# Expert-output epilogue: per-half bias add in the Vector engine's `result`, and the wait order before the Pool engine's accumulating scatter

A Trainium2 kernel in raw Bass, reviewed for correctness before it was run.

## The reference

~~~python
import numpy as np
import jax
import jax.numpy as jnp
def _softmax(x, axis=-1):
    return jax.nn.softmax(x, axis=axis)
def _gelu(x):
    return jax.nn.gelu(x, approximate=True)
def _silu(x):
    return jax.nn.silu(x)
def _sigmoid(x):
    return jax.nn.sigmoid(x)
def _layernorm(x, axis=-1, eps=1e-05):
    m = jnp.mean(x, axis=axis, keepdims=True)
    v = jnp.var(x, axis=axis, keepdims=True)
    return (x - m) / jnp.sqrt(v + eps)
def _scatter_add(tgt, idx, src, axis=0):
    return tgt.at[idx].add(src)
def _segment_sum(src, seg, n):
    return jax.ops.segment_sum(src, seg, n)
kernel_name = 'mk_adaln_d1_jaxref_r4_f00bca'
def setup_inputs(seed: int=0):
    np.random.seed(seed)
    _w = jnp.asarray
    def _L0_attn_setup():
        import jax, jax.numpy as jnp
        import numpy as np
        EPS = 1e-08
        def _combine(c1, c2):
            a1, b1 = c1
            a2, b2 = c2
            return (a1 * a2, a2 * b1 + b2)
        key = jax.random.key(seed)
        ks = jax.random.split(key, 5)
        B, S, D = (4, 512, 256)
        H = 2 * D
        x = jax.random.normal(ks[0], (B, S, D), dtype=jnp.float32)
        rms_scale = jnp.ones((D,), dtype=jnp.float32)
        split_scale = jax.random.uniform(ks[1], (D,), dtype=jnp.float32)
        W_K = jax.random.normal(ks[2], (D, H), dtype=jnp.float32) * D ** (-0.5)
        W_ugg = jax.random.normal(ks[3], (D, 3 * H), dtype=jnp.float32) * D ** (-0.5)
        W_out = jax.random.normal(ks[4], (H, D), dtype=jnp.float32) * H ** (-0.5)
        return {'x': x, 'rms_scale': rms_scale, 'split_scale': split_scale, 'W_K': W_K, 'W_ugg': W_ugg, 'W_out': W_out}
    _L0_attn_in = _L0_attn_setup()
    def _L0_ffn_setup():
        import jax, jax.numpy as jnp
        import numpy as np
        N_EMBED = 256
        FFN_HIDDEN = 1024
        NUM_EXPERTS = 8
        TOP_K = 2
        key = jax.random.key(seed)
        ks = jax.random.split(key, 8)
        d, f, E = (N_EMBED, FFN_HIDDEN, NUM_EXPERTS)
        s_d = 1.0 / np.sqrt(d)
        s_f = 1.0 / np.sqrt(f)
        return {'x': jax.random.normal(ks[0], (2, 512, d), dtype=jnp.float32), 'Wg': jax.random.uniform(ks[1], (d, E), jnp.float32, -s_d, s_d), 'bg': jax.random.uniform(ks[2], (E,), jnp.float32, -s_d, s_d), 'W1': jax.random.uniform(ks[3], (E, d, f), jnp.float32, -s_d, s_d), 'b1': jax.random.uniform(ks[4], (E, f), jnp.float32, -s_d, s_d), 'W2': jax.random.uniform(ks[5], (E, f, d), jnp.float32, -s_f, s_f), 'b2': jax.random.uniform(ks[6], (E, d), jnp.float32, -s_f, s_f)}
    _L0_ffn_in = _L0_ffn_setup()
    _L0_c = _w((lambda *s: np.random.randn(*s).astype(np.float32) * 0.05)(4, 256))
    _L0_wmod = _w((lambda *s: np.random.randn(*s).astype(np.float32) * 0.05)(256, 6 * 256) * 256 ** (-0.5))
    _d = {'L0_attn_x': _L0_attn_in['x'], 'L0_attn_rms_scale': _L0_attn_in['rms_scale'], 'L0_attn_split_scale': _L0_attn_in['split_scale'], 'L0_attn_W_K': _L0_attn_in['W_K'], 'L0_attn_W_ugg': _L0_attn_in['W_ugg'], 'L0_attn_W_out': _L0_attn_in['W_out'], 'L0_ffn_Wg': _L0_ffn_in['Wg'], 'L0_ffn_bg': _L0_ffn_in['bg'], 'L0_ffn_W1': _L0_ffn_in['W1'], 'L0_ffn_b1': _L0_ffn_in['b1'], 'L0_ffn_W2': _L0_ffn_in['W2'], 'L0_ffn_b2': _L0_ffn_in['b2'], 'L0_c': _L0_c, 'L0_wmod': _L0_wmod}
    _x0 = _d['L0_attn_x']
    _d['L0_attn_x'] = jax.random.normal(jax.random.fold_in(jax.random.key(seed), 1), (4, 1024, 256), dtype=_x0.dtype)
    del _x0
    return _d
def reference(L0_attn_x, L0_attn_rms_scale, L0_attn_split_scale, L0_attn_W_K, L0_attn_W_ugg, L0_attn_W_out, L0_ffn_Wg, L0_ffn_bg, L0_ffn_W1, L0_ffn_b1, L0_ffn_W2, L0_ffn_b2, L0_c, L0_wmod):
    def _L0_attn_ref(x, rms_scale, split_scale, W_K, W_ugg, W_out):
        import jax, jax.numpy as jnp
        import numpy as np
        EPS = 1e-08
        def _combine(c1, c2):
            a1, b1 = c1
            a2, b2 = c2
            return (a1 * a2, a2 * b1 + b2)
        B, S, D = x.shape
        residual = x
        norm = jnp.linalg.norm(x, axis=-1, keepdims=True) * D ** (-0.5)
        xn = rms_scale * x / (norm + EPS) * split_scale
        K = jax.nn.sigmoid(xn @ W_K)
        u, g_in, g_out = jnp.split(xn @ W_ugg, 3, axis=-1)
        u = u * jax.nn.sigmoid(g_in) * (1.0 - K)
        g_out = jax.nn.sigmoid(g_out)
        Kshift = jnp.concatenate([jnp.zeros_like(K[:, :1]), K[:, :-1]], axis=1)
        _, outputs = jax.lax.associative_scan(_combine, (Kshift, u), axis=1)
        y = outputs * g_out @ W_out
        return y + residual
    def _L0_ffn_ref(x, Wg, bg, W1, b1, W2, b2):
        import jax, jax.numpy as jnp
        import numpy as np
        N_EMBED = 256
        FFN_HIDDEN = 1024
        NUM_EXPERTS = 8
        TOP_K = 2
        gate_scores = jax.nn.softmax(x @ Wg + bg, axis=-1)
        topk_scores, topk_idx = jax.lax.top_k(gate_scores, TOP_K)
        topk_scores = topk_scores / (jnp.sum(topk_scores, axis=-1, keepdims=True) + 1e-08)
        onehot = jax.nn.one_hot(topk_idx, NUM_EXPERTS, dtype=x.dtype)
        combine_w = jnp.einsum('bsk,bske->bse', topk_scores, onehot)
        output = jnp.zeros_like(x)
        for e in range(NUM_EXPERTS):
            h = jax.nn.gelu(x @ W1[e] + b1[e])
            y = h @ W2[e] + b2[e]
            output = output + y * combine_w[..., e:e + 1]
        return output
    x = L0_attn_x
    mod = (_silu(L0_c) @ L0_wmod).reshape(L0_c.shape[0], 6, 1, -1)
    sa, ca, ga, sb, cb, gb = (mod[:, 0], mod[:, 1], mod[:, 2], mod[:, 3], mod[:, 4], mod[:, 5])
    ga = (2 * (ga >= 0) - 1) * jnp.maximum(jnp.abs(ga), 0.25)
    gb = (2 * (gb >= 0) - 1) * jnp.maximum(jnp.abs(gb), 0.25)
    h = _layernorm(x, axis=-1) * (1 + ca) + sa
    x = x + ga * _L0_attn_ref(h, L0_attn_rms_scale, L0_attn_split_scale, L0_attn_W_K, L0_attn_W_ugg, L0_attn_W_out)
    h = _layernorm(x, axis=-1) * (1 + cb) + sb
    x = x + gb * _L0_ffn_ref(h, L0_ffn_Wg, L0_ffn_bg, L0_ffn_W1, L0_ffn_b1, L0_ffn_W2, L0_ffn_b2)
    return x
_drawn_inputs = setup_inputs
def setup_inputs(seed=0):
    import zlib
    import numpy as np
    out = dict(_drawn_inputs(seed))
    spreads = {'L0_attn_rms_scale': (1.0, 0.6)}
    factors = {'L0_attn_split_scale': 4.433,
     'L0_attn_W_K': 8.0,
     'L0_ffn_bg': 8.0,
     'L0_ffn_b1': 25.42,
     'L0_ffn_b2': 8.0}
    for name, (base, spread) in spreads.items():
        noise = np.random.default_rng([zlib.crc32(name.encode()), seed]).standard_normal(out[name].shape)
        drawn = base * np.exp(spread * noise) if base else spread * noise
        out[name] = jnp.asarray(drawn.astype(out[name].dtype))
    for name, factor in factors.items():
        out[name] = (out[name] * factor).astype(out[name].dtype)
    return out
~~~

## The kernel before

This version passed the check below.

Parts that the change does not touch are left out, as marked.

~~~python
from contextlib import ExitStack
import concourse.bass as bass
from concourse import mybir
F32 = mybir.dt.float32
F32R = mybir.dt.float32r
BF16 = mybir.dt.bfloat16
I32 = mybir.dt.int32
ALU = mybir.AluOpType
ACT = mybir.ActivationFunctionType
AX = mybir.AxisListType.X
D = 256
H = 512
E = 8
FF = 1024
NF = FF // 128
T = 512
TE = 256
MW = 8
DW = D + MW
NG = 8
NB = 4
TOK = NG * T
CAP = TOK
MAGIC = 0x5F3759DF
NE0, NE = 5, 8
SPARE = E * CAP + E * 256
SENT = 16 * 8
KINDS = (("k_ready", 0), ("in_gated", 2), ("scanned", 1), ("o_gated", 3))
X_LOADED = ("x_loaded0", "x_loaded1", "x_loaded2")
SEMAPHORES = (
# ... lines 31 to 41 left out
    "raw_loaded0", "raw_loaded1", "split_high1", "split_high2", "split_low1", "split_low2", "rows_loaded",
    "rows_turned", "rows_high", "rows_low", "layer1_done", "gelu_done", "hidden_low", "layer2_done", "y_taken",
    "y_ready", "y_sent0", "y_sent1", "dve_a", "dve_b", "dve_c", "dve_d", "act_own", "pool_own",
)
def build(nc, x, rms, split, W_K, W_ugg, W_out, Wg, bg, W1, b1, W2, b2, c, wmod, out):
    x_rows = x.rearrange("b s d -> (b s) d")
    out_rows = out.rearrange("b s d -> (b s) d")
    Xd = nc.dram_tensor("disp_x", (SPARE + 128, DW), F32, kind="Internal").ap()
    Xm = Xd.rearrange("r (q c) -> (r q) c", c=MW)
    modd = nc.dram_tensor("mod_rows", (NB, 6 * D), F32, kind="Internal").ap()
    def rows(t, g):
        return t[g * T:(g + 1) * T, :].rearrange("(j p) d -> p j d", p=128)
    with ExitStack() as ctx:
        def sb(stack, name, shape, dt=F32):
            return stack.enter_context(nc.sbuf_tensor(name, shape, dt))
# ... lines 57 to 109 left out
        tp = [ctx.enter_context(nc.psum_tensor(f"tp{i}", [128, 512], F32)) for i in range(2)]
        mm = [ctx.enter_context(nc.psum_tensor(f"mm{i}", [128, 512], F32)) for i in range(4)]
        yb = [ctx.enter_context(nc.psum_tensor(f"yb{i}", [128, 512], F32)) for i in range(2)]
# ... lines 113 to 122 left out
        SH, SL = [None, None], [None, None]
# ... lines 124 to 140 left out
        with ExitStack() as mixing:
            WH = sb(mixing, "WH", [128, 2, 2048], F32R)
            WL = sb(mixing, "WL", [128, 2, 2048], F32R)
# ... lines 144 to 156 left out
        SL[1] = sb(ctx, "SL1", [128, 4096], F32R)
        hl = sb(ctx, "hl", [128, NF, TE], F32R)
        hh = sb(ctx, "hh", [128, NF, TE], F32R)
        ysb = sb(ctx, "ysb", [128, 2, D])
        ytmp = sb(ctx, "ytmp", [128, 2, D])
        x2f = x2b[:, :, :, :].rearrange("p a j d -> p (a j d)")
        b2b = x2f.rearrange("p (e d) -> p e d", e=E)
# ... lines 164 to 179 left out
        S = {name: ctx.enter_context(nc.semaphore("s_" + name)) for name in SEMAPHORES}
        own = {"dve_a": 0, "dve_b": 0, "dve_c": 0, "act_own": 0, "pool_own": 0}
        def past(e, name, n):
            if n > 0:
                e.wait_ge(S[name], n)
        def bc(ap, j):
            return ap.unsqueeze(1).to_broadcast([128, j, ap.shape[-1]])
        def link(e, ins, name):
# ... lines 188 to 287 left out
        def sp_program(e):
# ... lines 289 to 292 left out
            def load_w2(n):
                raw = wraw[n % 2]
                e.dma_start(raw[:, 2048:4096].rearrange("p (c n) -> p c n", c=NF),
                            W2[n].rearrange("(c p) n -> p c n", p=128)).then_inc(S[f"raw_loaded{n % 2}"], 16)
            e.dma_start(xb[0][:, :, :], rows(x_rows, 0)).then_inc(S["x_loaded0"], 16)
# ... lines 298 to 414 left out
            for n in range(E):
                if n == 1:
                    e.wait_ge(S["pads_done"], 1)
                if n:
                    e.reg_load(r_last, nmint[0:1, n:n + 1])
                    e.reg_mov(r_pos, r_late[1] if n == 1 else 0)
                def tile(first, parts):
                    due("rows_turned", 1)
                    due("meta_copied", 1)
# ... lines 424 to 436 left out
        def pool_program(e):
# ... lines 438 to 475 left out
            e.tensor_copy(iof[:, 0:196], ioi[:, 0:196]).then_inc(S["iota_made"], 1)
            def token_columns():
                e.wait_ge(S["mod_made"], 5)
                e.wait_ge(S["pads_zeroed"], 16 * (E + 2))
                e.memset(h2all[:, :, D + 6:D + 8], 0.0).then_inc(S["meta_made"], 1)
                e.iota(h2all[:, :, D + 4].bitcast(I32), [[128, 4 * NG]], base=0, channel_multiplier=1)\
                    .then_inc(S["meta_made"], 1)
                e.iota(h2all[:, :, D + 5].rearrange("p (b t) -> p b t", b=NB).bitcast(I32), [[6, NB], [0, 8]], base=5,
                       channel_multiplier=0).then_inc(S["meta_made"], 1)
            def beside(g, hc):
                e.wait_ge(S["u_gated"], 4 * g + hc + 1)
            def ln1_modulate(g):
                b = g // 2
                if b == 0:
                    e.wait_ge(S["mod0_copied"], 2)
                else:
                    e.wait_ge(S[f"mod_loaded{b % 3}"], 16 * (b // 3 + 1))
                e.wait_ge(S["x_scaled"], g + 1)
                hg = hb[g % 4][:, :, :]
                link(e, e.tensor_tensor(hg, hg, bc(mod(b, 1), 4), ALU.mult), "pool_own")
                if g >= 2:
                    beside(g - 2, 2)
                e.tensor_tensor(hg, hg, bc(mod(b, 0), 4), ALU.add).then_inc(S["h_ready"], 1)
            def gate_wout(b):
                e.wait_ge(S["wout_loaded"], 16)
                e.wait_ge(S[f"mod_loaded{b % 3}"], 16 * (b // 3 + 1))
                past(e, "projected", 8 * (b - 1))
                e.tensor_tensor(wog[b % 2][:, :, :], wo[:, :, :], bc(mod(b, 2), 4), ALU.mult)\
                    .then_inc(S["wout_gated"], 1)
            def gate_h(g):
                b = g // 2
                e.wait_ge(S[f"mod_loaded{b % 3}"], 16 * (b // 3 + 1))
                e.wait_ge(S["xn_ready"], g + 1)
                e.wait_ge(S[X_LOADED[g % 3]], 16 * (g // 3 + 1))
                hg = hb[g % 4][:, :, :]
                link(e, e.tensor_tensor(hg, hg, bc(mod(b, 2), 4), ALU.mult), "pool_own")
                e.tensor_tensor(hg, hg, xb[g % 3][:, :, :], ALU.add).then_inc(S["hx_ready"], 1)
            def ln2_modulate(g):
                b = g // 2
                e.wait_ge(S["x2_scaled"], g + 1)
                hv = h2all[:, 4 * g:4 * g + 4, 0:D]
                link(e, e.tensor_tensor(hv, hv, bc(mod(b, 4), 4), ALU.mult), "pool_own")
                if g + 1 < NG - 1:
                    beside(g + 1, 3)
                e.tensor_tensor(hv, hv, bc(mod(b, 3), 4), ALU.add).then_inc(S["h2_ready"], 1)
            def ln2_modulate_half(half):
                g = NG - 1
                b = g // 2
                e.wait_ge(S["x2_scaled_last"], half + 1)
                for j in range(4 * g + 2 * half, 4 * g + 2 * half + 2):
                    hv = h2all[:, j, 0:D]
                    link(e, e.tensor_tensor(hv, hv, mod(b, 4), ALU.mult), "pool_own")
                    i = e.tensor_tensor(hv, hv, mod(b, 3), ALU.add)
                i.then_inc(S["h2_ready_last"], 1)
            def send(g, half):
                for n in range(4 * half, 4 * half + 4):
                    send_one(g, n)
            def send_one(g, n):
                name = "sent0" if g < 4 else "sent4" if g == 4 else "sent5" if g == 5 else "sent6"
                e.wait_ge(S["places_ready"], g + 1)
                e.wait_ge(S["weights_ready"], g + 1)
                e.wait_ge(S["pads_sent0"], 32)
                e.wait_ge(S["pads_zeroed"], 16 * (E + 2))
                j = 4 * g + n // 2
                e.indirect_dma_start(out=Xd, out_offset=bass.IndirectOffsetOnAxis(ap=pos[:, n % 2, j:j + 1], axis=0),
                                     in_=h2all[:, j, :], in_offset=None).then_inc(S[name], 16)
            for g in range(NG):
                if g == 0:
                    gate_wout(0)
                    ln1_modulate(1)
                beside(g, 0)
                gate_h(g)
                if g == 1:
                    token_columns()
                if g >= 3:
                    send(g - 3, 1)
                beside(g, 1)
                if g == NG - 1:
                    split_low(e, 0, 4)
                    split_low(e, 0, 5)
                if g + 2 < NG:
                    ln1_modulate(g + 2)
                if g >= 1:
                    ln2_modulate(g - 1)
                if g % 2 == 1 and g + 1 < NG:
                    gate_wout(g // 2 + 1)
                if g == 2:
                    e.wait_ge(S["pad_places"], 1)
                    e.wait_ge(S["pads_zeroed"], 16 * (E + 2))
                    pads_put(e, 0)
                if 2 <= g < NG - 1:
                    send(g - 2, 0)
            g = NG - 1
            due, grow, to_registers = counter(e, "pool", ("y_ready", "meta_copied", "y_sent0", "y_sent1", "gb_loaded"))
            def gather():
                due("meta_copied", 1)
                for j in range(2):
                    e.indirect_dma_start(out=gbr[:, j, :], out_offset=None, in_=modd.rearrange("b (n d) -> (b n) d", d=D),
                                         in_offset=bass.IndirectOffsetOnAxis(ap=xm[:, j, 5:6].bitcast(I32), axis=0))\
                        .then_inc(S["gb_loaded"], 16)
            def add(j):
                e.indirect_dma_start(out=out_rows, out_offset=bass.IndirectOffsetOnAxis(ap=tokb[:, j:j + 1], axis=0),
                                     in_=ysb[:, j, :], in_offset=None, compute_op=ALU.add)\
                    .then_inc(S["y_sent1" if j else "y_sent0"], 16)
            def add_first():
                due("y_ready", 1)
                due("y_sent0")
                due("y_sent1")
                add(0)
            def add_second():
                due("y_sent0", 16)
                add(1)
                grow("y_sent1", 16)
            e.wait_ge(S["main_done"], 16 * (NG - 1))
            gather()
            for n in range(8):
                e.wait_ge(S["gelu_done"], n)
                send_one(g - 2, n)
            late = iter([(g - 1, n) for n in range(8)] + [(g, n) for n in range(8)])
            def next_send():
                for g_, n in late:
                    send_one(g_, n)
                    return
            for i in range(NE):
                if i == 0:
                    e.wait_ge(S["x2_stored0"], 16 * (NG // 2))
                    e.wait_ge(S["x2_stored1"], 16 * (NG // 2))
                if i >= 2:
                    next_send()
                add_first()
                if i == 0:
                    ln2_modulate_half(0)
                    ln2_modulate_half(1)
                if i >= 2:
                    next_send()
                due("y_ready", 1)
                gather()
                if i >= 2:
                    next_send()
                add_second()
                if i >= 1:
                    next_send()
            e.wait_ge(S["pad_places"], 2)
            e.wait_ge(S["few_ready"], 1)
            r_few = e.alloc_register("pool_few")
            e.reg_load(r_few, few[0:1, 0:1])
            with e.If_ne(r_few, 0):
                for n in range(1, E):
                    pads_put(e, n)
                e.wait_ge(S["pads_sent1"], 32 * (E - 1))
            e.sem_inc(S["pads_done"], 1)
            e.wait_ge(S["counts_ready"], 2)
            ks = counts_of(e)
            to_registers()
            for n in range(E):
                def tile(first, parts):
                    if first and n + 1 < E:
                        e.wait_ge(S["split_low1"], 4 * (n + 2))
                        e.wait_ge(S["split_low2"], 4 * (n + 1) + 1)
                        for q in range(5, 8):
                            split_low(e, n + 1, q)
                    add_first()
                    if parts == 2:
                        due("y_ready", 1)
                    gather()
                    if parts == 2:
                        add_second()
                    else:
                        grow("y_sent0", 16)
                if n:
                    tile(True, 2)
                more_tiles(e, ks, n, tile)
            due("gb_loaded", 32)
            due("y_sent0")
            due("y_sent1")
        def act_program(e):
            due, grow, to_registers = counter(e, "act", ("layer1_done", "layer2_done", "rows_turned"))
            def weights_high(part, k):
                cols = kinds_of(part)
                e.wait_ge(S[("wk_loaded", "wugg_loaded")[part]], 16)
                e.wait_ge(S["scale_made"], 1)
                e.activation(WH[:, k, cols], wat[:, k, cols], ACT.Copy, scale=sv[:, k:k + 1]).then_inc(S["w_high"], 1)
            def mod_rows(n):
                e.wait_ge(S["mod_made"], n + 3)
                e.activation(modr[:, n * 512:(n + 1) * 512], mm[n][0:NB, :], ACT.Copy).then_inc(S["mod_copied"], 1)
            def ln1_scale(g):
                e.wait_ge(S["x_stats"], g + 1)
                past(e, "x2_ready", g - 3)
                for j in range(4):
                    i = e.activation(hb[g % 4][:, j, :], xb[g % 3][:, j, :], ACT.Identity,
                                     scale=rsn[:, g % 2, 0, j:j + 1], bias=rsn[:, g % 2, 1, j:j + 1])
                i.then_inc(S["x_scaled"], 1)
            def ln1_square(g):
                e.wait_ge(S["h_ready"], g + 1)
                past(e, "rms_ready", g - 1)
                past(e, "h_squared", g)
                for j in range(4):
                    i = e.activation(sqj[:, j, :], hb[g % 4][:, j, :], ACT.Square, accum_out=ss[:, g % 2, j:j + 1])
                i.then_inc(S["h_squared"], 1)
            def ln1_xn(g):
                e.wait_ge(S["rms_ready"], g + 1)
                past(e, "xn_turned", 2 * g)
                for j in range(4):
                    i = e.activation(xnb[:, j, :], hb[g % 4][:, j, :], ACT.Copy, scale=rin[:, g % 2, j:j + 1])
                i.then_inc(S["xn_ready"], 1)
            def xn_high(g):
                for k in range(2):
                    e.wait_ge(S["xn_turned"], 2 * g + k + 1)
                    past(e, "main_done", 16 * (g - 1))
                    e.activation(xh[g % 2][:, k, :], tp[k][:, :], ACT.Copy).then_inc(S["xn_high"], 1)
            def gates_in(g, hc):
                n = 4 * g + hc
                past(e, "scanned", n - 3)
                past(e, "k_ready", n - 3)
# ... lines 690 to 760 left out
            for g in range(NG):
# ... lines 762 to 803 left out
                if g == NG - 2:
                    e.wait_ge(S["wout_gated"], NB)
                    for q in range(4):
                        split_high(e, 0, q)
            def gelu(n, f, parts):
                c_ = slice(0, 128 * parts)
                due("layer1_done", 1)
                due("layer2_done", 1)
                bias = vT[:, n * NF + f:n * NF + f + 1]
                e.activation(hh[:, f, c_], mm[f % 4][:, c_], ACT.Gelu_apprx_tanh, bias=bias)
                e.activation(mm[f % 4][:, c_], mm[f % 4][:, c_], ACT.Gelu_apprx_tanh, bias=bias)\
# ... lines 815 to 820 left out
            for i in range(NE):
                for f in range(NF):
                    gelu(early(i), f, 2)
                    if i == 0 and f == 1:
# ... lines 825 to 851 left out
            for n in range(E):
                def tile(first, parts):
                    for f in range(NF):
                        gelu(n, f, parts)
                        if first and n + 1 < E and f >= 4:
                            split_high(e, n + 1, f)
# ... lines 858 to 861 left out
        def pe_program(e):
            due, grow, to_registers = counter(e, "pe", ("hidden_low", "y_taken", "rows_loaded", "rows_low"))
            def main_part(g, hc, part):
                n = 4 * g + hc
# ... lines 866 to 891 left out
            def project(g, hc):
# ... lines 893 to 897 left out
                for j in range(4):
                    i = e.matmul(yb[j // 2][:, (j % 2) * D:(j % 2 + 1) * D], og[:, n % 2, j * 128:(j + 1) * 128],
                                 wog[(g // 2) % 2][:, hc, :], start=(hc == 0 and j % 2 == 0), stop=(hc == 3),
                                 skip_group_check=True)
# ... lines 902 to 932 left out
            def rank(g):
# ... lines 934 to 939 left out
                for q in range(1, 4):
                    e.matmul(o[:, E * q:4 * E], ones[:, :], flat[:, 0:E * (4 - q)], start=False, stop=False,
                             skip_group_check=True)
                i = e.matmul(o, ones[:, :], bc(csum[:, :], 4), start=False, stop=True, skip_group_check=True)
                if g in (NG - 3, NG - 2):
                    i = e.matmul(at_base(g), ones[:, :], csum[:, :], start=True, stop=True, skip_group_check=True)
# ... lines 946 to 956 left out
            def layer1(n, f):
# ... lines 958 to 964 left out
                i.then_inc(S["layer1_done"], 1)
            def layer2(n, f, parts):
                w2h, w2l = (t[n % 2][:, 2048:4096].rearrange("p (c n) -> p c n", c=NF) for t in (SH, SL))
                if f >= 4:
                    due("hidden_low", 1)
                for j in range(parts):
                    for t, (a, b) in enumerate(((hh, w2h), (hh, w2l), (hl, w2h))):
                        i = e.matmul(yb[0][:, j * D:(j + 1) * D], a[:, f, j * 128:(j + 1) * 128], b[:, f, :],
                                     start=(f == 0 and j == 0 and t == 0), stop=(f == NF - 1 and t == 2),
                                     skip_group_check=True)
                i.then_inc(S["layer2_done"], 1)
            e.wait_ge(S["const_made"], 6)
            e.wait_ge(S["vec_loaded"], 64)
            e.transpose(tp[0][:, 0:76], vrow[:, :], ident[0:76, 0:76]).then_inc(S["vec_turned"], 1)
            e.wait_ge(S["c_silu"], 1)
            e.wait_ge(S["wmod_loaded"], 16)
            for to, c0 in ((mm[3], D), (yb[0], 0)):
                for k in range(2):
                    i = e.matmul(to[:, 0:D], scT[:, k, 0:1].to_broadcast([128, 128]), wmod_sb[:, k, c0:c0 + D],
# ... lines 984 to 1019 left out
            g = NG - 1
            e.sem_inc(S["layer2_done"], NF)
            e.wait_ge(S["split_low1"], 4)
            for i in range(NE):
# ... lines 1024 to 1026 left out
                due("rows_low", 1)
                for f in range(NF):
                    if i == 0 and f < 4:
                        emptied, _ = KINDS[f]
# ... lines 1031 to 1050 left out
                    if f >= 4:
                        if f == 4 and i:
                            due("y_taken", 1)
                        layer2(n, f - 4, 2)
                layer2(n, NF - 4, 2)
                turn()
                for f in range(NF - 3, NF):
                    layer2(n, f, 2)
            e.wait_ge(S["counts_ready"], 2)
            ks = counts_of(e)
            to_registers()
            for n in range(E):
                if n:
                    split_done(e, n)
                def tile(first, parts):
                    due("rows_low", 1)
                    lag = 4 if parts == 2 else 6
                    for f in range(NF):
                        layer1(n, f)
                        if f == lag:
                            due("y_taken", 1)
                        if f >= lag:
                            layer2(n, f - lag, parts)
                    layer2(n, NF - lag, parts)
                    turn()
                    for f in range(NF - lag + 1, NF):
                        layer2(n, f, parts)
                if n:
                    tile(True, 2)
                more_tiles(e, ks, n, tile)
        def dve_program(e):
            due, grow, to_registers = counter(e, "dve", ("gelu_done", "rows_high", "layer2_done", "y_taken", "y_sent0", "y_sent1",
                                                         "rows_loaded", "gb_loaded", "dve_d"))
            def rsqrt(v, y, a):
# ... lines 1085 to 1162 left out
            def add_y(g):
# ... lines 1164 to 1169 left out
                for j in range(4):
                    i = e.scalar_tensor_tensor(x2b[:, g % 2, j, :], hb[g % 4][:, j, :], 1.0,
                                               yb[j // 2][:, (j % 2) * D:(j % 2 + 1) * D], ALU.mult, ALU.subtract,
                                               accum_out=sm2[:, 0, j:j + 1])
                i.then_inc(S["x2_ready"], 1)
# ... lines 1175 to 1184 left out
            def top2(g):
# ... lines 1186 to 1195 left out
                yield from lk(e, e.tensor_tensor(Lg[:, :, :], at_logits(g).rearrange("p (j e) -> p j e", j=4),
                                                 bc(bgb[:, :], 4), ALU.add), "dve_b")
                yield from lk(e, e.tensor_reduce(m1, Lg[:, :, :], AX, ALU.max), "dve_b")
                yield from first(Lg[:, :, :], m1, sel1)
# ... lines 1200 to 1272 left out
                x_, v = prex[:, 2, :, :], prex[:, 3, :, :]
                link(e, e.tensor_tensor(x_, rt[:, 2, 0:2, :], tq.unsqueeze(2).to_broadcast([128, 2, E]), ALU.subtract),
                     "dve_a")
                link(e, e.tensor_tensor(v, x_, ebase[:, 0:2, :], ALU.is_ge), "dve_a")
                link(e, e.scalar_tensor_tensor(v, selb[:, 0:2, :], 0.5, v, ALU.is_lt, ALU.mult), "dve_a")
                pads_go(0, 1)
            def pads_where():
                a, x_, v = (prex[:, q, :, :] for q in (0, 2, 3))
                link(e, e.tensor_tensor(a, ebase[:, 0:2, :], bc(nf[:, 0, :], 2), ALU.add), "dve_a")
                link(e, e.tensor_tensor(a, x_, a, ALU.is_ge), "dve_a")
                link(e, e.tensor_tensor(v, v, a, ALU.mult), "dve_a")
                pads_go(1, E)
            def counts():
                yield from lk(e, e.tensor_scalar(nf[:, 1, :], nf[:, 0, :], -128.0, None, ALU.add), "dve_a")
                e.tensor_scalar(nmint[:, :], nf[:, 1, :], 0.0, None, ALU.max).then_inc(S["counts_ready"], 1)
                yield
                yield from lk(e, e.tensor_reduce(kf3[:, 2:3], nf[:, 1, :], AX, ALU.min), "dve_a")
                e.tensor_scalar(few[:, :], kf3[:, 2:3], 0.0, None, ALU.is_lt).then_inc(S["few_ready"], 1)
                yield
            def tile_counts():
                e.tensor_scalar(less[:, 0:1], bounds[:, 5:6], float(TE), None, ALU.subtract)
                yield
                yield from lk(e, e.tensor_scalar(less[:, 1:2], bounds[:, 9:10], float(CAP), None, ALU.subtract), "dve_a")
                yield from lk(e, e.tensor_tensor(nf[:, :, 0:2], nf[:, :, 0:2], bc(less[:, :], 2), ALU.subtract), "dve_a")
                yield from lk(e, e.tensor_tensor(ncmp[:, :, :, :], nf[:, :, :].unsqueeze(3).to_broadcast([128, 2, E, 14]),
                                                 thr.unsqueeze(1).to_broadcast([128, 2, E, 14]), ALU.is_gt), "dve_a")
                yield from lk(e, e.tensor_reduce(kf2[:, :, :], ncmp[:, :, :, :], AX, ALU.add), "dve_a")
                yield from lk(e, e.scalar_tensor_tensor(kf2[:, 0, :], kf2[:, 0, :], 2.0, kf2[:, 1, :], ALU.add, ALU.add), "dve_a")
                yield from lk(e, e.tensor_tensor(kf2[:, 0, :], kf2[:, 0, :], iof[:, 196:204], ALU.mult), "dve_a")
                yield from lk(e, e.tensor_reduce(kf3[:, 0:2], kf2[:, 0, :].rearrange("p (h i) -> p h i", h=2), AX, ALU.add), "dve_a")
                e.tensor_copy(kpk[:, :], kf3[:, 0:2]).then_inc(S["counts_ready"], 1)
                yield
            weave(ln1_stats(0))
            e.wait_ge(S["mod_made"], 1)
            e.tensor_scalar(mb[:, 0, D:2 * D], mm[3][:, 0:D], 1.0, None, ALU.add).then_inc(S["mod0_copied"], 1)
            e.wait_ge(S["mod_made"], 2)
            e.tensor_copy(mb[:, 0, 0:D], yb[0][:, 0:D]).then_inc(S["mod0_copied"], 1)
            e.wait_ge(S["mod0_copied"], 2)
            e.wait_ge(S["x_scaled"], 1)
            link(e, e.tensor_tensor(hb[0][:, :, :], hb[0][:, :, :], bc(mod(0, 1), 4), ALU.mult), "dve_a")
            e.tensor_tensor(hb[0][:, :, :], hb[0][:, :, :], bc(mod(0, 0), 4), ALU.add).then_inc(S["h_ready"], 1)
            weights_low(0, 0)
            weights_low(0, 1)
            weave(ln1_norm(0))
            weights_low(1, 0)
            weights_low(1, 1)
            xn_low(0)
            for g in range(NG):
                if g == 0:
                    mod_guards()
                    weave(ln1_stats(1))
                elif g + 2 < NG:
                    weave(ln1_stats(g + 2), ln1_norm(g + 1))
                elif g + 1 < NG:
                    weave(ln1_norm(g + 1))
                else:
                    e.wait_ge(S["x2_ready"], NG - 2)
                    for q in range(4):
                        split_low(e, 0, q)
                recur(g, 0)
                if g >= 1:
                    add_y(g - 1)
                if g >= 2:
                    weave(top2(g - 2))
                recur(g, 1)
                if g == 0:
                    weave(ln1_norm(1), ln1_stats(2))
                weave(*([ln2_stats(g - 1)] if g >= 1 else []), *([place(g - 2), gate_weights(g - 2)] if g >= 2 else []))
                if g == 2:
                    pads()
                recur(g, 2)
                if g + 1 < NG:
                    xn_low(g + 1)
                else:
                    e.wait_ge(S["xn_turned"], 2 * NG)
                    for q in range(6, 8):
                        split_low(e, 0, q)
                    low_rows()
                    columns()
                recur(g, 3)
            a, b, c_ = (wsl[:, q, :, :] for q in range(3))
            at = xm[:, :, 2:4]
            def mark(ins):
                ins.then_inc(S["dve_d"], 1)
            def hidden(f, parts):
                w_ = slice(0, 128 * parts)
                due("gelu_done", 1)
                e.tensor_tensor(hl[:, f, w_], mm[f % 4][:, w_], hh[:, f, w_].bitcast(F32), ALU.subtract)\
                    .then_inc(S["hidden_low"], 1)
            def row_weights(f, end, following):
                if f in range(1, 6):
                    due("dve_d", 1)
                if f == 0:
                    mark(e.tensor_tensor(a, at, nom[:, :].unsqueeze(2).to_broadcast([128, 2, 2]), ALU.is_ge))
                if f == 1:
                    mark(e.scalar_tensor_tensor(b, at, end, a, ALU.is_lt, ALU.mult))
                if f == 2:
                    mark(e.tensor_tensor(c_, b, xm[:, :, 0:2], ALU.mult))
                if f == 3:
                    mark(e.tensor_reduce(wB[:, :], c_, AX, ALU.add))
                if f == 4:
                    mark(following())
                if f == 5:
                    mark(e.tensor_reduce(tokn[:, :], xm[:, :, 4].bitcast(I32).unsqueeze(2), AX, ALU.max))
            def result(b2row, parts, fresh):
                due("layer2_done", NF)
                e.tensor_tensor(ytmp[:, 0:parts, :], yb[0][:, 0:parts * D].rearrange("p (j d) -> p j d", j=parts),
                                bc(b2row, parts), ALU.add).then_inc(S["y_taken"], 1)
                due("y_taken", 1)
                for j in range(parts):
                    if not fresh:
                        due("y_sent1" if j else "y_sent0", 16)
                    mark(e.tensor_reduce(tokb[:, j:j + 1], tokn[:, j:j + 1].unsqueeze(2), AX, ALU.max))
                    due("dve_d", 1)
                    e.scalar_tensor_tensor(ysb[:, j, :], ytmp[:, j, :], wB[:, j:j + 1], gbr[:, j, :],
                                           ALU.mult, ALU.mult).then_inc(S["y_ready"], 1)
            g = NG - 1
            grow("layer2_done", NF)
            mark(e.tensor_tensor(nom[:, :], nom0, bounds[:, 0:1].to_broadcast([128, 2]), ALU.add))
            due("dve_d", 1)
            e.wait_ge(S["main_done"], 16 * NG)
            e.wait_ge(S["b2_loaded0"], 16)
            choice, spread, second = top2(g - 1), ln2_stats(g), top2(g)
            places, shares = place(g - 1), gate_weights(g - 1)
            last_places, last_shares, totals, loops = place(g), gate_weights(g), counts(), tile_counts()
            for i in range(NE):
                if i == NE0:
                    e.wait_ge(S["b2_loaded1"], 16)
                q = i + 1 if i < NE0 else i + 2
                following = NE0 if i == NE - 1 else q + 1 if i == NE0 - 1 else q
                for f in range(NF):
                    hidden(f, 2)
                    row_weights(f, bounds[:, q:q + 1], lambda: e.tensor_tensor(
                        nom[:, :], nom0, bounds[:, following:following + 1].to_broadcast([128, 2]), ALU.add))
                    if i == 0 and f == 1:
                        add_y(g)
                    if i == 0 and f in (3, 4):
                        some(3, choice)
                    if i == 0 and f >= 5:
                        some(2, choice, spread)
                    if i == 1 and f == 0:
                        weave(spread)
                    if i == 1 and f >= 2:
                        some(2, places)
                        some(1, shares)
                    if i == 2 and f == 0:
                        weave(places, shares)
                    if i == 2 and f in (1, 2):
                        split_low(e, 1, f + 3)
                    if i == 2 and f >= 3:
                        some(3, second)
                    if i == 3 and f in range(1, 7):
                        some(2, last_places)
                        some(1, last_shares)
                    if i == 3 and f == 7:
                        weave(last_places, last_shares, totals)
                    if i == 4 and f < 6:
                        split_low(e, 1, f if f < 4 else f + 2)
                    if i == 4 and f == 6:
                        pads_where()
                    if i == 5 and f < 5:
                        some(2, loops)
                    if i == 5 and f == 5:
                        weave(loops)
                due("dve_d", 1)
                low_rows()
                due("gb_loaded", 32)
                columns()
                if i == 0:
                    weave(choice)
                    some(4, spread)
                if i == 2:
                    weave(second)
                result(b2b[:, 1, :] if early(i) else b2e[:, :], 2, i == 0)
            ks = counts_of(e)
            to_registers()
            for n in range(E):
                if n == 1:
                    mark(e.tensor_tensor(nom[:, :], nom0, bounds[:, 9:10].to_broadcast([128, 2]), ALU.add))
                    due("dve_d", 1)
                elif n:
                    mark(e.tensor_scalar(nom[:, :], nom0, float(n * CAP), None, ALU.add))
                    due("dve_d", 1)
                def tile(first, parts):
                    for f in range(NF):
                        hidden(f, parts)
                        row_weights(f, float((n + 1) * CAP), lambda: e.tensor_scalar(nom[:, :], nom[:, :], float(TE), None, ALU.add))
                        if first and n + 1 < E:
                            if f < 4:
                                split_high(e, n + 1, f)
                            if f in range(1, 6):
                                split_low(e, n + 1, f - 1)
                    due("dve_d", 1)
                    low_rows()
                    due("gb_loaded", 32)
                    columns()
                    result(b2b[:, n, :] if n else b2e[:, :], parts, False)
                if n:
                    tile(True, 2)
                more_tiles(e, ks, n, tile)
        block = ctx.enter_context(nc.Block())
        @block.sync
        def _(e):
            sp_program(e)
        @block.gpsimd
        def _(e):
            pool_program(e)
        @block.scalar
        def _(e):
            act_program(e)
        @block.tensor
        def _(e):
            pe_program(e)
        @block.vector
        def _(e):
            dve_program(e)
INPUTS = ("L0_attn_x", "L0_attn_rms_scale", "L0_attn_split_scale", "L0_attn_W_K", "L0_attn_W_ugg", "L0_attn_W_out",
          "L0_ffn_Wg", "L0_ffn_bg", "L0_ffn_W1", "L0_ffn_b1", "L0_ffn_W2", "L0_ffn_b2", "L0_c", "L0_wmod")
def kernel(**inputs):
# ... lines 1492 to 1496 left out
    for name in INPUTS:
        a = np.ascontiguousarray(inputs[name])
        arrays["in_" + name] = a
        args.append(nc.dram_tensor("in_" + name, a.shape, mybir.dt.from_np(a.dtype), kind="ExternalInput").ap())
    out = nc.dram_tensor("out_x", (NB, TOK // NB, D), F32, kind="ExternalOutput").ap()
# ... lines 1502 to 1505 left out
~~~

## The change

The bias add that empties `yb[0]` is split by 128-row half. The first half's `ysb` rows can then be finished and announced through `y_ready` before the second half is read out of PSUM. `y_taken` moves to the last half, so the Tensor engine still reuses the bank only after everything has been read. On the Pool engine, `add_first` now waits for its own earlier scatters before it waits for the new result, so that the wait nearest the scatter is the one expected to be last.

~~~diff
--- before.py
+++ after.py
@@ -577,11 +577,11 @@
                 e.indirect_dma_start(out=out_rows, out_offset=bass.IndirectOffsetOnAxis(ap=tokb[:, j:j + 1], axis=0),
                                      in_=ysb[:, j, :], in_offset=None, compute_op=ALU.add)\
                     .then_inc(S["y_sent1" if j else "y_sent0"], 16)
             def add_first():
-                due("y_ready", 1)
                 due("y_sent0")
                 due("y_sent1")
+                due("y_ready", 1)
                 add(0)
             def add_second():
                 due("y_sent0", 16)
                 add(1)
@@ -1374,13 +1374,17 @@
                     mark(following())
                 if f == 5:
                     mark(e.tensor_reduce(tokn[:, :], xm[:, :, 4].bitcast(I32).unsqueeze(2), AX, ALU.max))
             def result(b2row, parts, fresh):
-                due("layer2_done", NF)
-                e.tensor_tensor(ytmp[:, 0:parts, :], yb[0][:, 0:parts * D].rearrange("p (j d) -> p j d", j=parts),
-                                bc(b2row, parts), ALU.add).then_inc(S["y_taken"], 1)
-                due("y_taken", 1)
                 for j in range(parts):
+                    if j == 0:
+                        due("layer2_done", NF)
+                    i = e.tensor_tensor(ytmp[:, j, :], yb[0][:, j * D:(j + 1) * D], b2row, ALU.add)
+                    if j == parts - 1:
+                        i.then_inc(S["y_taken"], 1)
+                        due("y_taken", 1)
+                    else:
+                        mark(i)
                     if not fresh:
                         due("y_sent1" if j else "y_sent0", 16)
                     mark(e.tensor_reduce(tokb[:, j:j + 1], tokn[:, j:j + 1].unsqueeze(2), AX, ALU.max))
                     due("dve_d", 1)
~~~

## The check

The check is the build for the chip, then a run in the instruction-level simulator with its race detector on. The run must end, and the outputs must be finite and agree with the reference within bounds. The ways it can end:

A. it passes
B. a data race: two accesses to the same memory (SBUF, PSUM or DRAM) that nothing orders, a PSUM bank conflict among them
C. a semaphore race: a wait that different increments can meet, or an increment or clear that is not ordered with a wait and can change what the wait sees
D. deadlock or hang: instructions wait on each other for ever, whether the build finds the cycle, the simulator stops, or the run times out
E. NaN or inf turns up in an output or on the way
F. wrong values: finite, but they differ from the reference by more than the check allows
G. a read of memory that was never written or still holds another tile's data, or an access out of bounds
H. the build refuses the kernel: no space, an operand or instruction that the hardware rules do not allow, or a check of the builder such as low-precision accumulation
I. the chip stops the program with an error

## The review, before the run

**Pool order in `add_first`.** The same three waits stand before `add(0)`, only permuted. `due("y_sent0")` and `due("y_sent1")` name counts of scatters the Pool engine has already issued, so they need nothing from the coming tile. The accumulating scatters stay serialised. Safe.

**PSUM `yb[0]`.** Both reads come after `due("layer2_done", NF)`, taken once at `j == 0`. `y_taken` sits on the last add, and engine order puts the other add before it. The kernel already relies on that rule, for example in `add_y`, where only the last of four instructions increments `x2_ready`. The Tensor engine still sees one `y_taken` per tile. Safe.

**Deadlock.** `y_taken` now comes after the wait on the previous tile's `y_sent0`. That scatter needs the previous `y_ready` and sends whose places were computed earlier. Tile 0 is `fresh` and has no such wait. No cycle found.

**Shapes.** `ytmp[:, j, :]`, `yb[0][:, j*D:(j+1)*D]` and `b2row` are all [128, 256]. Only one input is in PSUM. Safe.

**`tokb` and `ysb` to the Pool engine.** `y_ready` is on the `scalar_tensor_tensor`, which follows the `tokb` reduce on the same engine. Reuse is held by `due("y_sent1" if j else "y_sent0", 16)`. Safe.

**`dve_d` counts.** This is the place to trust least. `mark` only increments the semaphore. The expected value grows only in `due("dve_d", 1)`, judging by every visible use, since `counter` itself is not shown.
- Before the change, a tile had six marks in `row_weights` against five waits there plus one after the loop. `result` had two marks against two waits. It balanced.
- Now, with `parts == 2`, `result` marks the first add, `tokb[0]` and `tokb[1]`. That is three increments against two `due("dve_d", 1)`.
- With `parts == 1` the only add takes the `y_taken` branch, so that case still balances.

Let both sides be c when tile 0 enters `result`.
1. The first add makes c+1 and the first `tokb` reduce makes c+2, while the wait asks for c+1. That covers `ytmp[:, 0, :]`, so tile 0 itself is fine.
2. The second `tokb` reduce makes c+3, while the wait asks for c+2. The expectation is now one behind.
3. In tile 1, `row_weights(0)` writes `a` and makes c+4. At f=1 the wait asks for c+3, which the old `tokb[1]` reduce already supplied. `weave(spread)` may happen to cover `a` here through its own links.
4. At f=1, `b` is written and makes c+5. No woven work follows at i=1, f=1.
5. At f=2 the wait asks for c+4, which proves only that `a` is done. Then `tensor_tensor(c_, b, xm[:, :, 0:2], ALU.mult)` reads `b`.

Only `hidden(2)` lies between that write and read. Its `gelu_done` wait follows from work that does not depend on `b`. So the write and read of `b` in `wsl` have no semaphore between them.

The lag grows by one with every two-part tile. In tile 1's `result`, the wait meant to cover the first add is already met. The `scalar_tensor_tensor` therefore reads `ytmp[:, 0, :]` unordered as well.

Same-engine order does not excuse this. The Trainium skill's page on VectorE perf modes says the pipeline drain does not make a read-after-write on that engine safe without a semaphore. The kernel links such pairs everywhere, even with other instructions between them.

**Kind of failure.** All `dve_d` increments come from one engine in order, so which increment meets a given wait is fixed. It is the wrong one, which points to a data race rather than a semaphore race. The waits are too short, never too long, so nothing hangs. Values in an in-order run might well stay right, but the detector should stop it first.

Chances: A 6%, B 84%, C 5%, D 1%, E 0.5%, F 2%, G 0.5%, H 0.5%, I 0.5%.

Forecast: B.

## The result

The version failed with a data race.

~~~text
RaceCondition: Single-core race (core 0)
READ(wsl) without proper synchronization with prior op WRITE(wsl) which is DVE instruction #857, but this READ is only synchronized with DVE instructions through #855.
Prior Instruction I-12230 : DVE TensorScalarPtr wait:S[s_dve_d]>=10 out=[dt.float32@wsl_set+4:[[12, 128], [1, 4]]] in=[dt.float32@xm_set+2:[[16, 128], [8, 2], [1, 2]], dt.float32@bounds_set+2:[[10, 128], [1, 1]], dt.float32@wsl_set:[[12, 128], [1, 4]]] op0=AluOpType.is_lt reverse0=False op1=AluOpType.mult reverse1=False apply_transpose=False is_tensor_scalar_addr=False is_scalar_tensor_tensor=True is_tensor_tensor_scan=False negate_second_output=False  update:S[s_dve_d]++1
Current Instruction I-12234 : DVE TensorTensor wait:S[s_dve_d]>=11 out=[dt.float32@wsl_set+8:[[12, 128], [1, 4]]] in=[dt.float32@wsl_set+4:[[12, 128], [1, 4]], dt.float32@xm_set:[[16, 128], [8, 2], [1, 2]]] op=AluOpType.mult  update:S[s_dve_d]++1
~~~

## The repair

A later version passed the same check. Against the failing version:

~~~diff
--- before.py
+++ after.py
@@ -1381,19 +1381,19 @@
                     i = e.tensor_tensor(ytmp[:, j, :], yb[0][:, j * D:(j + 1) * D], b2row, ALU.add)
                     if j == parts - 1:
                         i.then_inc(S["y_taken"], 1)
                         due("y_taken", 1)
                     else:
                         mark(i)
                     if not fresh:
                         due("y_sent1" if j else "y_sent0", 16)
                     mark(e.tensor_reduce(tokb[:, j:j + 1], tokn[:, j:j + 1].unsqueeze(2), AX, ALU.max))
-                    due("dve_d", 1)
+                    due("dve_d", 1 if j == parts - 1 else 2)
                     e.scalar_tensor_tensor(ysb[:, j, :], ytmp[:, j, :], wB[:, j:j + 1], gbr[:, j, :],
                                            ALU.mult, ALU.mult).then_inc(S["y_ready"], 1)
             g = NG - 1
             grow("layer2_done", NF)
             mark(e.tensor_tensor(nom[:, :], nom0, bounds[:, 0:1].to_broadcast([128, 2]), ALU.add))
             due("dve_d", 1)
             e.wait_ge(S["main_done"], 16 * NG)
             e.wait_ge(S["b2_loaded0"], 16)
             choice, spread, second = top2(g - 1), ln2_stats(g), top2(g)
~~~

## Why

The cause is an unbalanced count on `dve_d` in `result`. The change adds `mark(i)` for every half but the last, and leaves the one `due("dve_d", 1)` per half as it was. With `parts == 2` the function now makes three increments: the first add and the two `tokb` reduces. It raises the expected value only twice.

The numbers in the tool's message follow from a count from the start. `counter` is left out, so it is taken that `due` raises the expected value and waits for it.

- Before the loop, the mark on `nom` makes 1 and the `due` after it waits for 1.
- Tile `i == 0`: `row_weights` marks make 2 to 7. Its waits at f = 1 to 5 ask for 2 to 6, and the `due` after the loop asks for 7.
- `result` of that tile: the first add makes 8 and the first `tokb` reduce makes 9, while the wait asks for 8. The second `tokb` reduce makes 10, while the wait asks for 9.
- Tile `i == 1`, f = 0: writing `a` makes 11.
- f = 1: the instruction that writes `b` waits for 10, and its own increment makes 12.
- f = 2: the `tensor_tensor` that reads `b` waits for 11.

The message shows exactly these waits: `wait:S[s_dve_d]>=10` on the writer of `wsl` at offset 4, and `wait:S[s_dve_d]>=11` on the reader of that offset. Value 11 is supplied by the write of `a`, so the wait proves nothing about `b`, which supplies 12. Before the change the waits were the same 10 and 11, but `a` supplied 10 and `b` supplied 11. The change therefore did not alter these waits; one extra increment made them too early.

The shortfall is not confined to this pair. It grows by one with each two-part tile, since nothing later in the code shown makes it up, and it weakens every later `due("dve_d", 1)` there.

The repair changes one line: `due("dve_d", 1 if j == parts - 1 else 2)`. For `parts == 2` the two halves now raise the expectation by 2 and 1, matching the three marks. In tile 0 the waits become 9 and 10, so tile 1 waits for 11 before `b` and 12 before the read of `b`. The first half's wait also covers both the add into `ytmp[:, 0, :]` and the reduce into `tokb[:, 0:1]`. For `parts == 1` the amount is 1 and there is one mark, as before.

This is a cure. The waits again name the producers they were written for, and the repaired version passed the check.

The split of the bias add brought in the extra mark, but neither the split itself, nor the move of `y_taken` to the last half, nor the new order of waits in `add_first` had to be undone. All three remain in the version that passed.

Two things stay open. At f = 1 in tile 1, `b` reads `a` under a wait that does not cover `a`, yet the tool reported the next pair. Some other link, perhaps in `weave(spread)`, may order the two, but that is not shown. Nor does the single message say which later pairs the detector would also have refused.

## On a chip

Harm on a chip is possible but not shown. The Trainium skill's page on VectorE perf modes reports stale reads on trn2 between consecutive Vector instructions with no semaphore, and also that one intervening Vector instruction removed them in its measurement. In the code `hidden(2, 2)` issues an instruction between the write and the read of `b`, so the reported pair might read correctly, though nothing there promises it.

## The review in hindsight

The review was right. The deciding step was to count increments and raises on `dve_d` for both values of `parts`: "That is three increments against two `due("dve_d", 1)`." It then carried the shortfall into the next tile and named the pair that the tool reported, the write of `b` at f = 1 and its read at f = 2. With c = 7, its c+3 and c+4 are the 10 and 11 of the message.

Choosing B over C also rested on a reason: all increments come from one engine in order, so the wait is met by a fixed but wrong increment.

In tile 0 the Pool engine's read of `tokb[:, 0:1]` rests on engine order. The short wait there covered `ytmp[:, 0, :]` but no longer the reduce into `tokb[:, 0:1]`, and the review let the later instruction's `y_ready` stand for it. The kernel already relies on engine order in that way, for example in `add_y`, and the message names nothing there. The run does not show whether that read alone would have been refused.

## What to carry to other kernels

When a change adds an increment to a counted semaphore, total the increments against the raises of the expected value for every variant of the code, here `parts == 1` and `parts == 2`. A surplus increment need not hang anything: it can make later waits pass early, and the tool may report it in code that the change never touched. Carry the difference into the next trip and ask which instruction now supplies the value each wait names.
